# A change to a kernel

A Trainium2 kernel in raw Bass. Each change is traced through the code before it is run; then its result is given, and at the end why.

## The inputs

From the reference program:

~~~python
kernel_name = 'mk_adaln_d1_jaxref_r4_c97d4c'
~~~

The reference program's inputs, by name, type and shape:

~~~text
L0_attn_x: float32 [2, 2048, 256]
L0_attn_rms_mix_w: float32 [256]
L0_attn_rms_ffn_w: float32 [256]
L0_attn_Wg: float32 [256, 256]
L0_attn_bg: float32 [256]
L0_attn_Wv: float32 [256, 256]
L0_attn_bv: float32 [256]
L0_attn_Wd: float32 [256, 256]
L0_attn_bd: float32 [256]
L0_attn_W_gate: float32 [768, 256]
L0_attn_W_up: float32 [768, 256]
L0_attn_W_out: float32 [256, 768]
L0_ffn_router_w: float32 [256, 8]
L0_ffn_w1: float32 [8, 256, 704]
L0_ffn_v1: float32 [8, 256, 704]
L0_ffn_w2: float32 [8, 704, 256]
L0_ffn_bias: float32 [256]
L0_c: float32 [2, 256]
L0_wmod: float32 [256, 1536]
~~~

## The kernel

This version passes the check below. Parts that the changes do not touch are left out, as marked.

~~~python
from contextlib import ExitStack
import numpy as np
import concourse.bass as bass
from concourse import mybir
P = 128
B, S, D = 2, 2048, 256
T = B * S
KD = D // P
BLK = 512
TPB = BLK // P
NBLK = T // BLK
FA = 768
# ... lines 13 to 34 left out
V_BIAS, V_MIX, V_FFN, V_N = 0, 3 * KD, 4 * KD, 5 * KD
TAB_EXPERT, TAB_ROW, TAB_SPLIT, TAB_LOAD, TAB_BEFORE, TAB_BUF, TAB_N = 0, 1, 2, 3, 4, 5, 6
M_S1, M_A1, M_S2, M_A2, M_GBB, M_N = 0, 1, 2, 3, 4, 5
def constants():
# ... lines 39 to 44 left out
    for b in range(B):
# ... lines 46 to 49 left out
    c[:, C_BUF:C_BUF + E] = np.arange(E) % 2 * EXPW
    return c
def on(q):
# ... lines 53 to 61 stand in the diff
        last[u[2]] = u
    return plan
RING_STEP = [
    ("gvd", 0, 0), ("gvd", 0, 1), ("gvd", 0, 2), ("gvd", 0, 3), ("gvd", 0, 4), ("gu", -1, 0), ("gu", -1, 1), ("out", -2, 0),
    ("gvd", 0, 5), ("out", -2, 1), ("gu", -1, 2), ("gu", -1, 3), ("gu", -1, 4), ("gu", -1, 5), ("gu", -1, 6), ("gu", -1, 7),
    ("gu", -1, 8), ("gu", -1, 9), ("gu", -1, 10), ("gu", -1, 11),
]
TP_STEP = [("xn2", -1, 0), ("xn2", -1, 1), ("h2", -3, 0), ("h2", -3, 1), ("state", 0, 0), ("state", 0, 1), ("xn", 1, 0), ("xn", 1, 1)]
def adaln_moe_kernel(nc, x, gvd_t, gu_t, out_t, vecs, cond_t, wmod, bias, router, w13, w2, consts, out):
    RING = 5
# ... lines 72 to 82 left out
    with ctx:
        def sem(name):
            return ctx.enter_context(nc.semaphore(name))
# ... lines 86 to 111 left out
        gu_hi, gu_lo = (at(f"gu_{s}", [P, KD, 2 * FA], F32R) for s in ("hi", "lo"))
# ... lines 113 to 115 left out
        gu_raw = at("gu_raw", [P, KD, 2 * FA], F32, hid_at)
        wmod_sb = at("wmod_sb", [P, KD, 6 * D], F32, hid_at + KD * 2 * FA * 4)
# ... lines 118 to 121 left out
        mod = at("mod", [P, B, M_N, D], F32)
        x_sb = at("x_sb", [P, TPB, D], F32)
        x_again = at("x_again", [P, 2, TPB, D], F32)
        h_sb = at("h_sb", [P, 2, TPB, D], F32)
        xa_sb = at("xa_sb", [P, 2, TPB, D], F32)
        g_raw = at("g_raw", [P, B * 2 * D], F32, place[0])
        xo_sb = at("xo_sb", [P, TPB, D], F32)
        xn_sb = at("xn_sb", [P, TPB, D], F32)
# ... lines 130 to 136 left out
        ct_rep = at("ct_rep", [P, KD * B, P], F32, place[0])
        hT_sb = at("hT_sb", [P, KD, BLK], F32)
        squares = at("squares", [P, TPB, D], F32)
        squares2 = at("squares2", [P, TPB, D], F32)
        vec = at("vec", [P, V_N], F32)
        half_bias = at("half_bias", [P, 3 * KD], F32)
# ... lines 143 to 150 left out
        ones_f = at("ones_f", [P, E], F32)
# ... lines 152 to 157 left out
        rstd = at("rstd", [P, TPB], F32)
        ssq = at("ssq", [P, TPB], F32)
        ms = at("ms", [P, TPB], F32)
        rms = at("rms", [P, TPB], F32)
# ... lines 162 to 199 left out
        ps = ctx.enter_context(nc.psum_tensor("ps", [P, 8, BLK], F32))
        tp = [ps[:, RING, :], ps[:, RING + 1, :]]
        rt = ps[:, RING + 2, :]
# ... lines 203 to 205 left out
        routed = nc.dram_tensor("routed", [ROWS, ROW], F32, kind="Internal").ap()
        xf = x.rearrange("b s d -> (b s) d")
        cn_in, consts_in, vec_in, cond_in = (sem(n) for n in ("cn_in", "consts_in", "vec_in", "cond_in"))
# ... lines 209 to 215 stand in the diff
        x_in = sem("x_in")
        bn, aggr, var_eps, rstd_r = sem("bn"), sem("aggr"), sem("var_eps"), sem("rstd_r")
        xh, h_scaled, h_ready = sem("xh"), sem("h_scaled"), sem("h_ready")
        ssq_r, ms_r, rms_r, xn_r = sem("ssq_r"), sem("ms_r"), sem("rms_r"), sem("xn_r")
        xnT_t, xnT_h, xnT_l = sem("xnT_t"), sem("xnT_h"), sem("xnT_l")
        gvd_mm, gvd_act = sem("gvd_mm"), sem("gvd_act")
        sigmoid_r, xs_r, dec_r, scanned, carried = sem("sigmoid_r"), sem("xs_r"), sem("dec_r"), sem("scanned"), sem("carried")
        sT_t, xa_r = sem("sT_t"), sem("xa_r")
        ssq2_r, ms2_r, rms2_r, xn2_r = sem("ssq2_r"), sem("ms2_r"), sem("rms2_r"), sem("xn2_r")
        xn2T_t, xn2T_h, xn2T_l = sem("xn2T_t"), sem("xn2T_h"), sem("xn2T_l")
        gu_mm = sem("gu_mm")
        sig_r, hf_r, hid_h, hid_l = (sem(n) for n in ("sig_r", "hf_r", "hid_h", "hid_l"))
        out_mm, xo_r = sem("out_mm"), sem("xo_r")
        x_again_in = [sem("x_again_in0"), sem("x_again_in1")]
        xg_r, x1_r = sem("xg_r"), sem("x1_r")
        bn2, aggr2, var_eps2, rstd2_r = sem("bn2"), sem("aggr2"), sem("var_eps2"), sem("rstd2_r")
        xh2, h2_scaled, h2_ready = sem("xh2"), sem("h2_scaled"), sem("h2_ready")
        base_r, base_out = sem("base_r"), sem("base_out")
        hT_t, hT_c = sem("hT_t"), sem("hT_c")
        logit_mm, z_r, exp_r, rank_mm = sem("logit_mm"), sem("z_r"), sem("exp_r"), sem("rank_mm")
        route, chosen_r, slots_r = sem("route"), sem("chosen_r"), sem("slots_r")
        scattered = [sem("scattered0"), sem("scattered1")]
        total_mm, tabs, tab_t, tab_ready = (sem(n) for n in ("total_mm", "tabs", "tab_t", "tab_ready"))
        TABS = 11
        slot_steps, marked = sem("slot_steps"), sem("marked")
        counted, pads_out = sem("counted"), sem("pads_out")
        we_hi, w13_lo, w2_lo, y_mm = sem("we_hi"), sem("w13_lo"), sem("w2_lo"), sem("y_mm")
# ... lines 243 to 273 left out
        def split_w13_hi(act, e, buf, t=None):
# ... lines 275 to 278 left out
            for o, n in PIECES[:2]:
                act.activation(w_moe_hi[:, bass.ds(buf + o, n)], raw[:, bass.ds(buf + o, n)], ACT.Copy).then_inc(we_hi, 1)
        def split_w2_hi(act, e, buf, t=None):
            act.activation(w_moe_hi[:, bass.ds(buf + W13, W2)], raw[:, bass.ds(buf + W13, W2)], ACT.Copy).then_inc(we_hi, 1)
# ... lines 283 to 306 left out
                n = eng.value_load(counts_i[0:1, e:e + 1], min_val=0, max_val=T)
                eng.dma_start(routed[bass.ds(n + e * REGION, P), :], pad_rows[:]).then_inc(pads_out, 16)
        def mark(g):
            return g.tensor_tensor(g_mark[:], cn[:, 0:1], cn[:, 0:1], ALU.add)
        MOD_BANK = {(0, 0): 0, (1, 0): 1, (0, 1): 2, (0, 2): 3, (1, 1): 4, (1, 2): RING + 2}
        def mod_ps(b, n):
            return ps[:, MOD_BANK[b, n // 2], (n % 2) * D:(n % 2 + 1) * D]
        def f32(ap):
            return ap.bitcast(F32)
        block = ctx.enter_context(nc.Block())
        @block.sync
        def _(sp):
            def load_x(q):
                if q >= 1:
                    sp.wait_ge(xh, q)
                sp.dma_start(x_sb[:], xf[bass.ds(q // 2 * BLK + q % 2 * S, BLK), :]
# ... lines 323 to 332 left out
            def load_wmod(n, lo, hi):
                sp.dma_start(wmod_sb[:, :, lo:hi], wmod[:, lo:hi].rearrange("(k p) n -> p k n", p=P)).then_inc(wmod_in[n], 16)
# ... lines 335 to 337 left out
            sp.dma_start(vec[:], vecs).then_inc(vec_in, 16)
# ... lines 339 to 342 left out
            sp.dma_start(gu_raw[:], gu_t.rearrange("(k p) n -> p k n", p=P)).then_inc(raw_in[1], 16)
            sp.dma_start(rw_sb[:], router).then_inc(consts_in, 16)
            sp.dma_start(bias_row[:], bias.partition_broadcast(P)).then_inc(consts_in, 16)
# ... lines 346 to 367 left out
        @block.tensor
        def _(pe):
            def three(dst, a_hi, a_lo, b_hi, b_lo, first, last):
# ... lines 371 to 387 stand in the diff
                kind, c = n % 3, n // 3
                wait_bank(pe, "gvd", q, n)
                if n == 0:
# ... lines 391 to 398 stand in the diff
                               xnT_hi[:, k, :], xnT_lo[:, k, :], k == 0, k == KD - 1)
                mm.then_inc(gvd_mm, 1)
            def state_transposes(q, u):
                pe.wait_ge(carried, (q + 1) * KD)
                wait_transpose(pe, "state", q, u)
                for i in range(2):
                    for c in range(KD):
                        t = (2 * u + i) * P
                        mm = pe.transpose(tp[u][:, i * D + c * P:i * D + (c + 1) * P], sg_sb[:, c, t:t + P], ident)
                mm.then_inc(sT_t, 1)
            def xn2_transposes(q, c):
                pe.wait_ge(xn2_r, q + 1)
                wait_transpose(pe, "xn2", q, c)
                for i in range(TPB):
                    mm = pe.transpose(tp[c][:, i * P:(i + 1) * P], xn2_sb[:, i, c * P:(c + 1) * P], ident)
                mm.then_inc(xn2T_t, 1)
            def gate_up(q, n):
                m, j = n // 2, n % 2
                if n == 0:
                    pe.wait_ge(xn2T_l, (q + 1) * KD)
                if q == 0 and n == 0:
                    pe.wait_ge(w_lo[1], KD)
                wait_bank(pe, "gu", q, n)
                w = slice(j * FA + m * P, j * FA + (m + 1) * P)
                for k in range(KD):
                    mm = three(bank("gu", q, n), gu_hi[:, k, w], gu_lo[:, k, w],
                               xn2T_hi[:, k, :], xn2T_lo[:, k, :], k == 0, k == KD - 1)
                mm.then_inc(gu_mm, 1)
            def ffn_out(q, u):
# ... lines 428 to 432 left out
                for i in range(2):
                    t = slice((2 * u + i) * P, (2 * u + i + 1) * P)
                    for k in range(KFA):
                        mm = three(bank("out", q, u)[:, i * D:(i + 1) * D], hid_hi[:, k, t], hid_lo[:, k, t],
                                   out_hi[:, k, :], out_lo[:, k, :], k == 0, k == KFA - 1)
                mm.then_inc(out_mm, 1)
            def h2_transposes(q, c):
                pe.wait_ge(h2_ready, q + 1)
                wait_transpose(pe, "h2", q, c)
                for i in range(TPB):
                    mm = pe.transpose(tp[c][:, i * P:(i + 1) * P], rows[:, q % 2, i, c * P:(c + 1) * P], ident)
                mm.then_inc(hT_t, 1)
            def router_logits(q):
# ... lines 446 to 449 left out
                for i in range(TPB):
                    for k in range(KD):
                        mm = pe.matmul(logits[:, i, :], hT_sb[:, k, i * P:(i + 1) * P], rw_sb[:, k, :],
                                       start=(k == 0), stop=(k == KD - 1))
                mm.then_inc(logit_mm, 1)
            def rank_tokens(q):
                pe.wait_ge(chosen_r, q + 1)
                for i in range(TPB):
# ... lines 458 to 460 left out
                    mm = pe.matmul(ranks[:, i, :], ones[:], seen_b[:], start=False, stop=True)
                mm.then_inc(rank_mm, 1)
            def step(r):
# ... lines 464 to 500 left out
                if on(r - 1):
                    gate_up(r - 1, 5)
                    gate_up(r - 1, 6)
                    gate_up(r - 1, 7)
                    gate_up(r - 1, 8)
                if on(r + 1):
                    xn_transposes(r + 1, 0)
                    xn_transposes(r + 1, 1)
                if on(r - 1):
                    gate_up(r - 1, 9)
                    gate_up(r - 1, 10)
# ... lines 512 to 523 stand in the diff
            pe.wait_ge(tabs, TABS)
            pe.transpose(tp[0][0:TAB_N, 0:P], tcol2[:], ident).then_inc(tab_t, 1)
        @block.scalar
# ... lines 527 to 534 stand in the diff
                i.then_inc(rows_copied, 1)
            def split_gvd():
                act.wait_ge(vec_in, 16)
                act.wait_ge(raw_in[0], 16)
# ... lines 539 to 568 stand in the diff
                    act.wait_ge(gvd_mm, q * 3 * KD)
                act.activation(xnT_hi[:, c, :], tp[c], ACT.Copy).then_inc(xnT_h, 1)
            def gvd_activation(q, n):
                kind, c = n % 3, n // 3
                if q == 0 and n == 0:
                    act.wait_ge(halved, 1)
                act.wait_ge(gvd_mm, q * 3 * KD + n + 1)
                if q >= 1 and kind == 0:
                    act.wait_ge(sT_t, q * 2)
                if q >= 1 and kind == 1:
                    act.wait_ge(scanned, (q - 1) * KD + c + 1)
                at_column = kind * KD + c
                if kind == 1:
                    act.activation(tv_sb[:, c, :], bank("gvd", q, n), ACT.Tanh,
                                   bias=vec[:, V_BIAS + at_column:V_BIAS + at_column + 1]).then_inc(gvd_act, 1)
                    act.wait_ge(gvd_act, q * 3 * KD + n)
                    act.activation(sg_sb[:, c, :], sg_sb[:, c, :], ACT.Identity, bias=half[:, 0:1], scale=0.5).then_inc(sigmoid_r, 1)
                else:
                    act.activation((sg_sb, None, dec_sb)[kind][:, c, :], bank("gvd", q, n), ACT.Tanh,
                                   bias=half_bias[:, at_column:at_column + 1], scale=0.5).then_inc(gvd_act, 1)
            def middle(q):
                if q >= 1:
                    act.wait_ge(rms2_r, q)
                mean_squares(q, squares2, xa_sb[:, q % 2], xa_r, 2 * q + 2, ssq2, ssq2_r)
            def xn2(q):
                act.wait_ge(rms2_r, q + 1)
                if q >= 1:
                    act.wait_ge(xn2T_t, q * KD)
                for i in range(TPB):
                    a = act.activation(xn2_sb[:, i, :], xa_sb[:, q % 2, i, :], ACT.Copy, scale=rms2[:, i:i + 1])
                a.then_inc(xn2_r, 1)
            def xn2_hi(q, c):
                act.wait_ge(xn2T_t, q * KD + c + 1)
                if c == 0 and q >= 1:
                    act.wait_ge(gu_mm, q * 2 * KFA)
                act.activation(xn2T_hi[:, c, :], tp[c], ACT.Copy).then_inc(xn2T_h, 1)
            def gate_silu(q, m):
                act.wait_ge(gu_mm, q * 2 * KFA + 2 * m + 1)
                if q >= 1 or m >= 2:
                    act.wait_ge(hf_r, q * KFA + m - 1)
                act.activation(sig_sb[:, m % 2, :], bank("gu", q, 2 * m), ACT.Silu).then_inc(sig_r, 1)
            def hidden_hi(q, m):
                act.wait_ge(hf_r, q * KFA + m + 1)
                if m == 0 and q >= 1:
                    act.wait_ge(out_mm, q * 2)
                act.activation(hid_hi[:, m, :], hf_sb[:, m % 2, :], ACT.Copy).then_inc(hid_h, 1)
            def h2_copy(q, c):
# ... lines 616 to 618 left out
                act.activation(hT_sb[:, c, :], tp[c], ACT.Copy).then_inc(hT_c, 1)
# ... lines 620 to 622 left out
            def step(r):
                if on(r):
                    gvd_activation(r, 0)
                if on(r - 1):
                    xn2_hi(r - 1, 0)
                if on(r - 2):
                    hidden_hi(r - 2, 4)
                if on(r):
                    gvd_activation(r, 1)
                if on(r - 1):
                    xn2_hi(r - 1, 1)
                if on(r):
# ... lines 635 to 642 stand in the diff
                    h2_copy(r - 3, 1)
                if on(r):
                    gvd_activation(r, 3)
# ... lines 646 to 653 stand in the diff
                    act.wait_ge(out_mm, NBLK * 2)
                    split_w13_hi(act, 0, 0)
                    split_w2_hi(act, 0, 0)
                if on(r):
                    gvd_activation(r, 5)
                if on(r + 1):
                    front(r + 1)
# ... lines 661 to 665 left out
                if on(r + 1):
                    xn(r + 1)
                if on(r):
                    middle(r)
                if on(r - 1):
                    hidden_hi(r - 1, 2)
                if on(r + 1):
                    xn_hi(r + 1, 0)
# ... lines 674 to 692 stand in the diff
            pad_experts(act, range(1, E, 2))
        @block.vector
        def _(v):
# ... lines 696 to 709 left out
            v.memset(seen[:], 0.0)
            v.memset(seen_b[:], 0.0).then_inc(slots_r, 1)
            v.memset(pad_rows[:], 0.0).then_inc(small_ready, 1)
# ... lines 713 to 748 stand in the diff
            def split_gvd():
                v.wait_ge(w_hi[0], 1)
                for k in range(KD):
                    i = v.scalar_tensor_tensor(gvd_lo[:, k, :], gvd_raw[:, k, :], vec[:, V_MIX + k:V_MIX + k + 1],
                                               f32(gvd_hi[:, k, :]), ALU.mult, ALU.subtract)
                i.then_inc(w_lo[0], 1)
            def split_gu(k):
                v.wait_ge(w_hi[1], k + 1)
                v.scalar_tensor_tensor(gu_lo[:, k, :], gu_raw[:, k, :], vec[:, V_FFN + k:V_FFN + k + 1],
                                       f32(gu_hi[:, k, :]), ALU.mult, ALU.subtract).then_inc(w_lo[1], 1)
            def split_out():
                v.wait_ge(w_hi[2], 1)
                v.tensor_tensor(out_lo[:].rearrange("p k n -> p (k n)"), out_raw[:],
                                f32(out_hi[:].rearrange("p k n -> p (k n)")), ALU.subtract).then_inc(w_lo[2], 1)
# ... lines 763 to 769 left out
            def front_stats(q):
                v.wait_ge(x_in, (q + 1) * 16)
                layer_norm_stats(q, x_sb, stats, mv, bn, aggr)
# ... lines 773 to 779 stand in the diff
                    a = v.scalar_tensor_tensor(h_sb[:, q % 2, i, :], x_sb[:, i, :], mv[:, i, 0:1],
                                               mod[:, q % 2, M_A1, :], ALU.subtract, ALU.mult)
                a.then_inc(xh, 1)
# ... lines 783 to 792 stand in the diff
            def scan(q, c):
                v.wait_ge(gvd_act, q * 3 * KD + 3 * c + 3)
                v.tensor_scalar(dec_sb[:, c, :], dec_sb[:, c, :], 0.499, 0.5, ALU.mult, ALU.add).then_inc(dec_r, 1)
                v.wait_ge(dec_r, q * KD + c + 1)
                v.wait_ge(xs_r, q * KD + c + 1)
                if q >= 1:
                    v.wait_ge(carried, q * KD)
                v.tensor_tensor_scan(sg_sb[:, c, :], dec_sb[:, c, :], tv_sb[:, c, :], carry[:, q % 2, c:c + 1],
                                     ALU.mult, ALU.add).then_inc(scanned, 1)
            def keep_last(q):
                for c in range(KD):
                    v.wait_ge(scanned, q * KD + c + 1)
                    v.tensor_copy(carry[:, q % 2, c:c + 1], sg_sb[:, c, BLK - 1:BLK]).then_inc(carried, 1)
            def add_state(q, u):
                v.wait_ge(sT_t, q * 2 + u + 1)
                t = slice(2 * u, 2 * u + 2)
                v.tensor_tensor(xa_sb[:, q % 2, t, :], tp[u].rearrange("p (i d) -> p i d", d=D),
                                h_sb[:, q % 2, t, :], ALU.add).then_inc(xa_r, 1)
            def xn2_lo(q, c):
                v.wait_ge(xn2T_h, q * KD + c + 1)
                v.tensor_tensor(xn2T_lo[:, c, :], tp[c], f32(xn2T_hi[:, c, :]), ALU.subtract).then_inc(xn2T_l, 1)
            def hidden(q, m):
                v.wait_ge(sig_r, q * KFA + m + 1)
                v.wait_ge(gu_mm, q * 2 * KFA + 2 * m + 2)
                if q >= 1 or m >= 2:
                    v.wait_ge(hid_l, q * KFA + m - 1)
                v.tensor_tensor(hf_sb[:, m % 2, :], bank("gu", q, 2 * m + 1), sig_sb[:, m % 2, :], ALU.mult).then_inc(hf_r, 1)
            def add_ffn(q, u):
# ... lines 821 to 824 left out
                v.tensor_tensor(xo_sb[:, t, :], bank("out", q, u).rearrange("p (i d) -> p i d", d=D),
                                xa_sb[:, q % 2, t, :], ALU.add).then_inc(xo_r, 1)
            def gate_xo(q):
                v.wait_ge(xo_r, (q + 1) * 2)
                v.tensor_tensor(xo_sb[:], xo_sb[:], gates[:, q % 2, 0, :].unsqueeze(1).to_broadcast([P, TPB, D]),
                                ALU.mult).then_inc(xg_r, 1)
# ... lines 831 to 868 left out
            def place_top2(q):
# ... lines 870 to 876 left out
                v.tensor_tensor(rows[:, q % 2, :, D:D + E], chosen[:], pp[:], ALU.mult).then_inc(chosen_r, 1)
# ... lines 878 to 892 left out
            def step(r):
# ... lines 894 to 897 left out
                if on(r - 1):
                    hidden(r - 1, 0)
                if on(r):
# ... lines 901 to 910 stand in the diff
                    add_ffn(r - 2, 0)
                if on(r - 3):
# ... lines 913 to 915 left out
                if on(r):
                    keep_last(r)
                if on(r - 2):
                    gate_xo(r - 2)
                if on(r - 1):
                    hidden(r - 1, 1)
                if on(r):
                    add_state(r, 0)
# ... lines 924 to 931 stand in the diff
                    norm2_stats(r - 2)
                if on(r + 1):
                    xn_lo(r + 1, 0)
# ... lines 935 to 956 stand in the diff
                if on(r - 3):
                    slots(r - 3)
                if r == 9:
                    split_w13_lo(v, 0, 0, pieces=[0])
# ... lines 961 to 969 stand in the diff
            link(v.tensor_copy(counts[:], total))
            v.tensor_copy(counts_i[:], counts[:]).then_inc(counted, 1)
            link(v.tensor_scalar(tiles_f[:], counts[:], 1.0, float(P - 1), ALU.max, ALU.add))
# ... lines 973 to 975 left out
            v.tensor_tensor_scan(tiles_end[:], ones_f[:], tiles_f[:], 0.0, ALU.mult, ALU.add)
# ... lines 977 to 996 left out
        def _(g):
# ... lines 998 to 1001 left out
            def front_rstd(q):
                g.wait_ge(aggr, (q + 1) * TPB)
                g.tensor_tensor(ve[:], mv[:, :, 1], eps_ln[:], ALU.add).then_inc(var_eps, 1)
                g.wait_ge(var_eps, q + 1)
                power(rstd, ve).then_inc(rstd_r, 1)
            def front_rms(q):
                g.wait_ge(ssq_r, q + 1)
                g.tensor_tensor(ms[:], ssq[:], eps_rms[:], ALU.add).then_inc(ms_r, 1)
                g.wait_ge(ms_r, q + 1)
                power(rms, ms).then_inc(rms_r, 1)
            def middle_rms(q):
                g.wait_ge(ssq2_r, q + 1)
                g.tensor_tensor(ms2[:], ssq2[:], eps_rms[:], ALU.add).then_inc(ms2_r, 1)
                g.wait_ge(ms2_r, q + 1)
                power(rms2, ms2).then_inc(rms2_r, 1)
            def gated_value(q, c):
                g.wait_ge(sigmoid_r, q * KD + c + 1)
                g.tensor_tensor(tv_sb[:, c, :], sg_sb[:, c, :], tv_sb[:, c, :], ALU.mult).then_inc(xs_r, 1)
            def hidden_lo(q, m):
                g.wait_ge(hid_h, q * KFA + m + 1)
                g.tensor_tensor(hid_lo[:, m, :], hf_sb[:, m % 2, :], f32(hid_hi[:, m, :]), ALU.subtract).then_inc(hid_l, 1)
            def residual(q):
                g.wait_ge(xg_r, q + 1)
                g.wait_ge(x_again_in[q % 2], (q // 2 + 1) * 16)
                g.tensor_tensor(x_again[:, q % 2], x_again[:, q % 2], xo_sb[:], ALU.add).then_inc(x1_r, 1)
            def norm2_rstd(q):
                g.wait_ge(aggr2, (q + 1) * TPB)
                g.tensor_tensor(ve2[:], mv2[:, :, 1], eps_ln[:], ALU.add).then_inc(var_eps2, 1)
                g.wait_ge(var_eps2, q + 1)
# ... lines 1031 to 1037 stand in the diff
            def pads():
                g.wait_ge(small_ready, 3)
                g.dma_start(routed[E * REGION:ROWS, :], pad_rows[:]).then_inc(scattered[0], 16)
                g.dma_start(out[T:T + P, :], pad_rows[:, 0:D]).then_inc(scattered[1], 16)
# ... lines 1042 to 1051 left out
            def step(r):
                if on(r + 1):
                    front_rstd(r + 1)
                if on(r - 3):
# ... lines 1056 to 1063 stand in the diff
                    gated_value(r, 0)
                if on(r - 2):
                    hidden_lo(r - 2, 5)
                if on(r):
                    gated_value(r, 1)
# ... lines 1069 to 1078 left out
                if on(r - 1):
                    hidden_lo(r - 1, 0)
                if on(r - 2):
                    residual(r - 2)
                if on(r - 1):
                    hidden_lo(r - 1, 1)
                if on(r):
# ... lines 1086 to 1092 stand in the diff
        rows_in = [sem(f"rows_in{n}") for n in range(SLOTS)]
        xT_t, xT_h, xT_l, a_mm, b_mm, gelu_r, hid_r = (sem(n) for n in ("xT_t", "xT_h", "xT_l", "a_mm", "b_mm", "gelu_r", "hid_r"))
        hidT_t, hidT_h, hidT_l, y_r = (sem(n) for n in ("hidT_t", "hidT_h", "hidT_l", "y_r"))
        gate_steps, gates_r, y_sum, added = sem("gate_steps"), sem("gates_r"), sem("y_sum"), sem("added")
        PS_Y, PS_HT, PS_XT = 3, 5, 7
        y_ps = [ps[:, PS_Y, 0:D], ps[:, PS_Y + 1, 0:D]]
        xT_ps = ps[:, PS_XT, 0:KD * P]
# ... lines 1100 to 1154 left out
        def _(pe):
# ... lines 1156 to 1159 left out
            def x_transposes(t):
# ... lines 1161 to 1163 left out
                for k in range(KD):
                    mm = pe.transpose(xT_ps[:, k * P:(k + 1) * P], x_moe[:, t.slot, k * P:(k + 1) * P], ident)
                mm.then_inc(xT_t, 1)
            def first_products(t, e):
                pe.wait_ge(w13_lo, e + 1)
                pe.wait_ge(xT_l, t.v + 1)
                for n, lo, hi in AB:
# ... lines 1171 to 1174 left out
                    for k in range(KD):
                        w = bass.ds((e & 1) * EXPW + (k * 2 * F + lo), hi - lo)
                        mm = three(ps[:, n, 0:hi - lo], xT_moe_hi[:, t.par, k, :], xT_moe_lo[:, t.par, k, :],
# ... lines 1178 to 1180 left out
            def hid_transposes(t):
# ... lines 1182 to 1184 left out
                for k in range(KF):
                    mm = pe.transpose(hidT_ps[:, k * P:(k + 1) * P], hid_moe[:, k * P:(k + 1) * P], ident)
# ... lines 1187 to 1354 left out
~~~

## The check

Each version is built for the chip and then run in the instruction-level simulator with its race detector on. The run must end, and the outputs must be finite and agree with the reference within bounds. A version can fail by a data race, a semaphore race, a deadlock, NaN or inf, wrong values, a read of memory that it has not written, or a refusal by the build. The simulator fills memory that was never written with NaN and refuses most reads of bytes that still belong to an earlier tile. The race detector takes semaphore waits and drains, with what follows from them, as order. Queue order serves between TensorE's matmuls and transposes, except in the row-tile case below; on another engine it does not order a compute instruction's write after an earlier compute instruction's read, whatever the distance. It also counts as data races, when nothing orders them, two engines on one PSUM bank and 32-partition quadrant, reads included; two matmuls from different row tiles of one tiling mode into one bank and quadrant; and two Pool instructions in which different Q7 cores both read or both write the same 16 partitions, the cores being counted from each operand's start partition. A wait on an engine's compute instruction covers its earlier compute instructions. Most reads of SBUF or PSUM bytes last written under another tensor's name are refused, padding included.

## Change 1, to the kernel above

~~~diff
--- before.py
+++ after.py
@@ -53,9 +53,12 @@
     return 0 <= q < NBLK
 def bank_plan(step, banks):
     order = [(kind, r + o, k) for r in range(-2, NBLK + 6) for kind, o, k in step if on(r + o)]
+    order.insert(order.index(("gu", 0, 0)), order.pop(order.index(("gvd", 1, 5))))
     return {u: (n % banks, order[n - banks] if n >= banks else None) for n, u in enumerate(order)}
 def transpose_plan(step):
     order = [(kind, r + o, c) for r in range(-2, NBLK + 6) for kind, o, c in step if on(r + o)]
+    for c in range(KD):
+        order.insert(order.index(("state", 0, 0)), order.pop(order.index(("xn", 1, c))))
     last, plan = {}, {}
     for u in order:
         plan[u] = last.get(u[2])
@@ -209,7 +212,7 @@
         wmod_in, raw_in = [sem(f"wmod_in{n}") for n in range(2)], [sem(f"raw_in{n}") for n in range(3)]
         small_ready, halved = sem("small_ready"), sem("halved")
         cond_act, cond_rep = sem("cond_act"), sem("cond_rep")
-        mod_mm, mod_rows = sem("mod_mm"), sem("mod_rows")
+        mod_mm, mod_rows, first_r = sem("mod_mm"), sem("mod_rows"), sem("first_r")
         w_hi, w_lo = ([sem(f"{n}_{part}") for n in ("gvd_w", "gu_w", "out_w")] for part in ("hi", "lo"))
         rows_copied = sem("rows_copied")
         raw_loaded, LOAD = sem("raw_loaded"), 16 * (2 + P // F_LAST)
@@ -371,17 +374,18 @@
                 pe.matmul(dst, a_hi, b_hi, start=first, stop=False)
                 pe.matmul(dst, a_lo, b_hi, start=False, stop=False)
                 return pe.matmul(dst, a_hi, b_lo, start=False, stop=last)
-            def modulation(b, n):
+            def modulation(b, n, lo, hi):
                 for k in range(KD):
-                    mm = pe.matmul(ps[:, MOD_BANK[b, n], :], ct_rep[:, k * B + b, :],
-                                   wmod_sb[:, k, n * BLK:(n + 1) * BLK], start=(k == 0), stop=(k == KD - 1))
+                    mm = pe.matmul(ps[:, MOD_BANK[b, n], lo:hi], ct_rep[:, k * B + b, :],
+                                   wmod_sb[:, k, n * BLK + lo:n * BLK + hi], start=(k == 0), stop=(k == KD - 1))
                 mm.then_inc(mod_mm, 1)
             def xn_transposes(q, c):
                 if q == 0 and c == 0:
                     pe.wait_ge(cn_in, 16)
-                pe.wait_ge(xn_r, q + 1)
                 wait_transpose(pe, "xn", q, c)
                 for i in range(TPB):
+                    if c == 0 and (q == 0 or i == 0):
+                        pe.wait_ge(xn_r, i + 1 if q == 0 else (q + 1) * TPB)
                     mm = pe.transpose(tp[c][:, i * P:(i + 1) * P], xn_sb[:, i, c * P:(c + 1) * P], ident)
                 mm.then_inc(xnT_t, 1)
             def gvd(q, n):
@@ -391,8 +395,12 @@
                     pe.wait_ge(xnT_l, (q + 1) * KD)
                 if q == 0 and n == 0:
                     pe.wait_ge(w_lo[0], 1)
-                    pe.wait_ge(mod_rows, 3)
+                if q == 0 and n < 2:
+                    pe.wait_ge(first_r, 2 * n + 2)
+                if q == 0 and n == 2:
                     pe.wait_ge(rows_copied, 1)
+                if q == 0 and n == 3:
+                    pe.wait_ge(mod_rows, 1)
                 w = slice(kind * D + c * P, kind * D + (c + 1) * P)
                 for k in range(KD):
                     mm = three(bank("gvd", q, n), gvd_hi[:, k, w], gvd_lo[:, k, w],
@@ -512,12 +520,51 @@
                     gate_up(r - 1, 11)
             pe.wait_ge(cond_rep, 1)
             pe.wait_ge(wmod_in[0], 16)
-            modulation(0, 0)
-            modulation(1, 0)
+            for b in range(B):
+                modulation(b, 0, D, 2 * D)
+                modulation(b, 0, 0, D)
             pe.wait_ge(wmod_in[1], 16)
-            for b, n in [(0, 1), (1, 1), (0, 2), (1, 2)]:
-                modulation(b, n)
-            for r in range(-1, 12):
+            modulation(0, 1, 0, BLK)
+            modulation(1, 1, 0, BLK)
+            xn_transposes(0, 0)
+            xn_transposes(0, 1)
+            modulation(0, 2, 0, BLK)
+            gvd(0, 0)
+            gvd(0, 1)
+            gvd(0, 2)
+            gvd(0, 3)
+            gvd(0, 4)
+            gvd(0, 5)
+            modulation(1, 2, 0, BLK)
+            xn_transposes(1, 0)
+            xn_transposes(1, 1)
+            gvd(1, 0)
+            state_transposes(0, 0)
+            state_transposes(0, 1)
+            gvd(1, 1)
+            gvd(1, 2)
+            gvd(1, 3)
+            gvd(1, 4)
+            xn2_transposes(0, 0)
+            xn2_transposes(0, 1)
+            gvd(1, 5)
+            gate_up(0, 0)
+            gate_up(0, 1)
+            gate_up(0, 2)
+            gate_up(0, 3)
+            gate_up(0, 4)
+            state_transposes(1, 0)
+            state_transposes(1, 1)
+            gate_up(0, 5)
+            gate_up(0, 6)
+            gate_up(0, 7)
+            gate_up(0, 8)
+            xn_transposes(2, 0)
+            xn_transposes(2, 1)
+            gate_up(0, 9)
+            gate_up(0, 10)
+            gate_up(0, 11)
+            for r in range(2, 12):
                 step(r)
             pe.wait_ge(slots_r, NBLK + 1)
             pe.matmul(total, ones[:], seen_b[:], start=True, stop=True).then_inc(total_mm, 1)
@@ -527,8 +574,15 @@
         def _(act):
             act.wait_ge(cond_in, 16)
             act.activation(ct_sig[:], ct[:], ACT.Silu).then_inc(cond_act, 1)
+            def first_rows(b):
+                if b == 0:
+                    act.wait_ge(small_ready, 1)
+                act.wait_ge(mod_mm, 2 * b + 1)
+                act.activation(mod[:, b, M_A1, :], mod_ps(b, 1), ACT.Identity, bias=ones_f[:, 0:1]).then_inc(first_r, 1)
+                act.wait_ge(mod_mm, 2 * b + 2)
+                act.activation(mod[:, b, M_S1, :], mod_ps(b, 0), ACT.Copy).then_inc(first_r, 1)
             def copy_rows():
-                act.wait_ge(mod_mm, 4)
+                act.wait_ge(mod_mm, 6)
                 for b in range(B):
                     act.activation(g_raw[:, (2 * b) * D:(2 * b + 1) * D], mod_ps(b, 2), ACT.Copy)
                     i = act.activation(mod[:, b, M_S2, :], mod_ps(b, 3), ACT.Copy)
@@ -539,30 +593,29 @@
                 for k in range(KD):
                     i = act.activation(gvd_hi[:, k, :], gvd_raw[:, k, :], ACT.Identity, scale=vec[:, V_MIX + k:V_MIX + k + 1])
                 i.then_inc(w_hi[0], 1)
-            def split_gu():
+            def split_gu(k):
                 act.wait_ge(raw_in[1], 16)
-                for k in range(KD):
-                    act.activation(gu_hi[:, k, :], gu_raw[:, k, :], ACT.Identity,
-                                   scale=vec[:, V_FFN + k:V_FFN + k + 1]).then_inc(w_hi[1], 1)
+                act.activation(gu_hi[:, k, :], gu_raw[:, k, :], ACT.Identity,
+                               scale=vec[:, V_FFN + k:V_FFN + k + 1]).then_inc(w_hi[1], 1)
             def split_out():
                 act.wait_ge(raw_in[2], 16)
                 act.activation(out_hi[:].rearrange("p k n -> p (k n)"), out_raw[:], ACT.Copy).then_inc(w_hi[2], 1)
             def mean_squares(q, squares, src, ready, count, dst, done):
-                act.wait_ge(ready, count)
-                for i in range(TPB):
+                for i in range(TPB):
+                    if i == 0 or count == 0:
+                        act.wait_ge(ready, count or i + 1)
                     a = act.activation(squares[:, i, :], src[:, i, :], ACT.Square, scale=D ** -0.5, accum_out=dst[:, i:i + 1])
                 a.then_inc(done, 1)
             def front(q):
                 if q >= 1:
                     act.wait_ge(rms_r, q)
-                mean_squares(q, squares, h_sb[:, q % 2], h_ready, q + 1, ssq, ssq_r)
+                mean_squares(q, squares, h_sb[:, q % 2], h_ready, 0 if q == 0 else (q + 1) * TPB, ssq, ssq_r)
             def xn(q):
                 act.wait_ge(rms_r, q + 1)
                 if q >= 1:
                     act.wait_ge(xnT_t, q * KD)
                 for i in range(TPB):
-                    a = act.activation(xn_sb[:, i, :], h_sb[:, q % 2, i, :], ACT.Copy, scale=rms[:, i:i + 1])
-                a.then_inc(xn_r, 1)
+                    act.activation(xn_sb[:, i, :], h_sb[:, q % 2, i, :], ACT.Copy, scale=rms[:, i:i + 1]).then_inc(xn_r, 1)
             def xn_hi(q, c):
                 act.wait_ge(xnT_t, q * KD + c + 1)
                 if c == 0 and q >= 1:
@@ -635,8 +688,6 @@
                     gvd_activation(r, 2)
                 if on(r - 3):
                     h2_copy(r - 3, 0)
-                if r == -3:
-                    split_gvd()
                 if on(r - 2):
                     hidden_hi(r - 2, 5)
                 if on(r - 3):
@@ -646,8 +697,6 @@
                     gvd_activation(r, 4)
                 if on(r - 1):
                     gate_silu(r - 1, 0)
-                if r == 1:
-                    split_out()
                 if on(r - 3):
                     router_exp(r - 3)
                 if r == 9:
@@ -674,19 +723,61 @@
                     xn_hi(r + 1, 1)
                 if on(r - 1):
                     gate_silu(r - 1, 3)
-                if r == -1:
-                    copy_rows()
                 if on(r):
                     xn2(r)
                 if on(r - 1):
                     hidden_hi(r - 1, 3)
                     gate_silu(r - 1, 4)
-                if r == -1:
-                    split_gu()
                 if on(r - 1):
                     gate_silu(r - 1, 5)
+            first_rows(0)
             split_gvd()
-            for r in range(-1, 11):
+            front(0)
+            first_rows(1)
+            xn(0)
+            xn_hi(0, 0)
+            xn_hi(0, 1)
+            copy_rows()
+            gvd_activation(0, 0)
+            gvd_activation(0, 1)
+            front(1)
+            gvd_activation(0, 2)
+            gvd_activation(0, 3)
+            gvd_activation(0, 4)
+            gvd_activation(0, 5)
+            xn(1)
+            xn_hi(1, 0)
+            xn_hi(1, 1)
+            split_gu(0)
+            split_gu(1)
+            gvd_activation(1, 0)
+            middle(0)
+            gvd_activation(1, 1)
+            xn2(0)
+            gvd_activation(1, 2)
+            gvd_activation(1, 3)
+            xn2_hi(0, 0)
+            xn2_hi(0, 1)
+            gvd_activation(1, 4)
+            gvd_activation(1, 5)
+            gate_silu(0, 0)
+            split_out()
+            front(2)
+            hidden_hi(0, 0)
+            gate_silu(0, 1)
+            gate_silu(0, 2)
+            hidden_hi(0, 1)
+            xn(2)
+            middle(1)
+            hidden_hi(0, 2)
+            xn_hi(2, 0)
+            xn_hi(2, 1)
+            gate_silu(0, 3)
+            xn2(1)
+            hidden_hi(0, 3)
+            gate_silu(0, 4)
+            gate_silu(0, 5)
+            for r in range(2, 11):
                 step(r)
             split_w13_hi(act, 1, EXPW)
             split_w2_hi(act, 1, EXPW)
@@ -713,36 +804,31 @@
             v.wait_ge(cond_act, 1)
             v.tensor_copy(ct_rep[:], ct_sig[:].rearrange("p k b -> p (k b)").unsqueeze(2).to_broadcast([P, KD * B, P]))\
                 .then_inc(cond_rep, 1)
-            v.wait_ge(vec_in, 16)
-            v.tensor_scalar(half_bias[:], vec[:, V_BIAS:V_BIAS + 3 * KD], 0.5, None, ALU.mult).then_inc(halved, 1)
+            def halve_biases():
+                v.wait_ge(vec_in, 16)
+                v.tensor_scalar(half_bias[:], vec[:, V_BIAS:V_BIAS + 3 * KD], 0.5, None, ALU.mult).then_inc(halved, 1)
             def small_constants():
                 v.wait_ge(cn_in, 16)
                 v.tensor_copy(tri[:], cn[:, C_TRI:C_TRI + P])
                 v.tensor_copy(tok_f[:].rearrange("p b i -> p (b i)"), cn[:, C_TOK:C_TOK + B * TPB]).then_inc(small_ready, 1)
                 v.wait_ge(small_ready, 2)
                 v.tensor_copy(pad_rows[:, ROW - 1:ROW], cn[:, C_PAD:C_PAD + 1]).then_inc(small_ready, 1)
-            def first_rows(b):
-                v.wait_ge(mod_mm, b + 1)
-                v.tensor_copy(mod[:, b, M_S1, :], mod_ps(b, 0))
-                v.tensor_scalar(mod[:, b, M_A1, :], mod_ps(b, 1), 1.0, None, ALU.add).then_inc(mod_rows, 1)
-            def last_rows():
-                v.wait_ge(mod_mm, 6)
-                for b in range(B):
-                    v.tensor_scalar(mod[:, b, M_A2, :], mod_ps(b, 4), 1.0, None, ALU.add)
-                    i = v.tensor_copy(g_raw[:, (2 * b + 1) * D:(2 * b + 2) * D], mod_ps(b, 5))
-                i.then_inc(mod_rows, 1)
+            def last_rows(b):
+                v.wait_ge(mod_mm, 7 + b)
+                v.tensor_scalar(mod[:, b, M_A2, :], mod_ps(b, 4), 1.0, None, ALU.add)
+                v.tensor_copy(g_raw[:, (2 * b + 1) * D:(2 * b + 2) * D], mod_ps(b, 5)).then_inc(mod_rows, 1)
             def gate_rows():
                 gf = gates[:].rearrange("p b g d -> p (b g d)")
                 v.wait_ge(consts_in, 32)
                 v.wait_ge(rows_copied, 1)
-                v.wait_ge(mod_rows, 3)
+                v.wait_ge(mod_rows, 2)
                 v.scalar_tensor_tensor(gf, g_raw[:], -1.0, g_raw[:], ALU.mult, ALU.max).then_inc(mod_rows, 1)
                 v.tensor_scalar(g_raw[:], g_raw[:], 0.0, 2.0, ALU.is_ge, ALU.mult).then_inc(mod_rows, 1)
+                v.wait_ge(mod_rows, 4)
+                v.tensor_scalar(gf, gf, 0.25, None, ALU.max).then_inc(mod_rows, 1)
                 v.wait_ge(mod_rows, 5)
-                v.tensor_scalar(gf, gf, 0.25, None, ALU.max).then_inc(mod_rows, 1)
+                v.scalar_tensor_tensor(gf, g_raw[:], -1.0, gf, ALU.add, ALU.mult).then_inc(mod_rows, 1)
                 v.wait_ge(mod_rows, 6)
-                v.scalar_tensor_tensor(gf, g_raw[:], -1.0, gf, ALU.add, ALU.mult).then_inc(mod_rows, 1)
-                v.wait_ge(mod_rows, 7)
                 for b in range(B):
                     i = v.tensor_tensor(mod[:, b, M_GBB, :], gates[:, b, 1, :], bias_row[:], ALU.mult)
                 i.then_inc(mod_rows, 1)
@@ -773,7 +859,7 @@
             def front_centre(q):
                 v.wait_ge(aggr, (q + 1) * TPB)
                 if q < B:
-                    v.wait_ge(mod_rows, q + 1)
+                    v.wait_ge(first_r, 2 * q + 1)
                 else:
                     v.wait_ge(xa_r, (q - 1) * 2)
                 for i in range(TPB):
@@ -783,10 +869,11 @@
             def front_scale(q):
                 v.wait_ge(rstd_r, q + 1)
                 v.wait_ge(xh, q + 1)
-                for i in range(TPB):
-                    a = v.scalar_tensor_tensor(h_sb[:, q % 2, i, :], h_sb[:, q % 2, i, :], rstd[:, i:i + 1],
-                                               mod[:, q % 2, M_S1, :], ALU.mult, ALU.add)
-                a.then_inc(h_ready, 1)
+                if q < B:
+                    v.wait_ge(first_r, 2 * q + 2)
+                for i in range(TPB):
+                    v.scalar_tensor_tensor(h_sb[:, q % 2, i, :], h_sb[:, q % 2, i, :], rstd[:, i:i + 1],
+                                           mod[:, q % 2, M_S1, :], ALU.mult, ALU.add).then_inc(h_ready, 1)
             def xn_lo(q, c):
                 v.wait_ge(xnT_h, q * KD + c + 1)
                 v.tensor_tensor(xnT_lo[:, c, :], tp[c], f32(xnT_hi[:, c, :]), ALU.subtract).then_inc(xnT_l, 1)
@@ -901,10 +988,6 @@
                     scan(r, 0)
                 if on(r - 3):
                     top2(r - 3)
-                if r == -1:
-                    first_rows(1)
-                    split_gvd()
-                    small_constants()
                 if on(r):
                     scan(r, 1)
                 if on(r - 2):
@@ -924,8 +1007,6 @@
                     add_state(r, 1)
                 if on(r + 2):
                     front_stats(r + 2)
-                if r == -1:
-                    last_rows()
                 if on(r - 1):
                     hidden(r - 1, 2)
                 if on(r - 2):
@@ -935,22 +1016,14 @@
                     xn_lo(r + 1, 1)
                 if on(r - 1):
                     hidden(r - 1, 3)
-                if r == 1:
-                    split_out()
                 if on(r - 2):
                     norm2_centre(r - 2)
                 if on(r - 1):
                     hidden(r - 1, 4)
-                if r == 0:
-                    split_gu(1)
                 if on(r - 2):
                     norm2_scale(r - 2)
-                if r == -2:
-                    first_rows(0)
                 if on(r - 1):
                     hidden(r - 1, 5)
-                if r == 0:
-                    split_gu(0)
                 if on(r):
                     xn2_lo(r, 0)
                     xn2_lo(r, 1)
@@ -961,9 +1034,54 @@
                 if on(r + 2):
                     front_centre(r + 2)
                     front_scale(r + 2)
-                if r == 1:
-                    gate_rows()
-            for r in range(-2, 11):
+            front_stats(0)
+            front_centre(0)
+            front_scale(0)
+            halve_biases()
+            split_gvd()
+            front_stats(1)
+            small_constants()
+            xn_lo(0, 0)
+            xn_lo(0, 1)
+            last_rows(0)
+            front_centre(1)
+            front_scale(1)
+            scan(0, 0)
+            scan(0, 1)
+            keep_last(0)
+            xn_lo(1, 0)
+            xn_lo(1, 1)
+            last_rows(1)
+            front_stats(2)
+            add_state(0, 0)
+            add_state(0, 1)
+            split_gu(0)
+            split_gu(1)
+            xn2_lo(0, 0)
+            xn2_lo(0, 1)
+            front_centre(2)
+            front_scale(2)
+            hidden(0, 0)
+            scan(1, 0)
+            scan(1, 1)
+            keep_last(1)
+            hidden(0, 1)
+            add_state(1, 0)
+            add_state(1, 1)
+            front_stats(3)
+            hidden(0, 2)
+            xn_lo(2, 0)
+            xn_lo(2, 1)
+            hidden(0, 3)
+            split_out()
+            hidden(0, 4)
+            hidden(0, 5)
+            xn2_lo(1, 0)
+            xn2_lo(1, 1)
+            front_centre(3)
+            front_scale(3)
+            gate_rows()
+            for r in range(2, 11):
                 step(r)
             v.wait_ge(total_mm, 1)
             link = chain(tabs, 0)
@@ -1031,7 +1149,7 @@
                 power(rstd2, ve2).then_inc(rstd2_r, 1)
             def result_base(q):
                 if q == 0:
-                    g.wait_ge(mod_rows, 8)
+                    g.wait_ge(mod_rows, 7)
                 g.wait_ge(xh2, q + 1)
                 g.wait_ge(x1_r, q + 1)
                 g.tensor_tensor(x_again[:, q % 2], x_again[:, q % 2], row(q % 2, M_GBB), ALU.add).then_inc(base_r, 1)
@@ -1056,8 +1174,6 @@
                     norm2_rstd(r - 3)
                 if on(r - 2):
                     hidden_lo(r - 2, 3)
-                if r == 1:
-                    pads()
                 if on(r - 2):
                     hidden_lo(r - 2, 4)
                 if on(r):
@@ -1086,7 +1202,23 @@
                     middle_rms(r)
                 if on(r - 1):
                     hidden_lo(r - 1, 2)
-            for r in range(-1, 12):
+            front_rstd(0)
+            front_rms(0)
+            front_rstd(1)
+            gated_value(0, 0)
+            front_rms(1)
+            gated_value(0, 1)
+            middle_rms(0)
+            front_rstd(2)
+            pads()
+            gated_value(1, 0)
+            gated_value(1, 1)
+            front_rms(2)
+            hidden_lo(0, 0)
+            hidden_lo(0, 1)
+            middle_rms(1)
+            hidden_lo(0, 2)
+            for r in range(2, 12):
                 step(r)
             for e in range(2):
                 split_w2_lo(g, e, e * EXPW)
~~~

### Trace

1. Hunks in diff order:
- `bank_plan`, `transpose_plan`: move ("gvd",1,5) before ("gu",0,0) and ("xn",1,c) before ("state",0,0).
- Semaphore `first_r` is new.
- PE `modulation(b, n, lo, hi)`: column pieces of a MOD_BANK bank; `xn_transposes` waits `xn_r` per tile at q=0.
- `gvd` at q=0: waits `first_r`, `rows_copied`, `mod_rows` by n.
- PE prologue: steps -1..1 written out by hand.
- ACT: `first_rows` moves here from Vector; `copy_rows` waits `mod_mm` 6; `split_gu(k)`; `h_ready` and `xn_r` count tiles; prologue by hand.
- Vector: `halve_biases`, `last_rows(b)`, `gate_rows` counts less one, `front_centre`/`front_scale` on `first_r`; prologue by hand.
- Pool: `mod_rows` 7 instead of 8; `pads()` moved; prologue by hand.

2. Do the plans match the PE order? At r=1 the ring order has gvd(1,0..4), gu(0,0), gu(0,1), gvd(1,5). The insert index is taken first, and the popped item lies after it, so gvd(1,5) lands directly before gu(0,0). PE issues `gvd(1, 5)` then `gate_up(0, 0)`. For transposes, the first pass gives xn(0,0), xn(0,1), xn(1,0), state(0,0), state(0,1), xn(1,1); the second puts xn(1,1) ahead of state(0,0). PE runs xn 0, xn 1, state 0, xn2 0, state 1, xn 2. They agree.

3. `mod_mm` values. The loop over b issues (0,0) columns 256:512, giving 1; (0,0) columns 0:256, giving 2; (1,0) likewise, giving 3 and 4. Then (0,1) gives 5, (1,1) gives 6, (0,2) gives 7, (1,2) gives 8. `mod_ps(b, 1)` is columns 256:512 of the bank of (b,0), so A1 is complete at 2b+1 and S1 at 2b+2. `copy_rows` at 6 has (0,1) and (1,1); `last_rows(b)` at 7+b has (b,2). The data counts are right.

4. Are the bank accesses ordered too? `MOD_BANK` gives (0,0) bank 0. PE writes `ps[:, 0, 256:512]` and increments `mod_mm` to 1, then goes straight on to `modulation(b, 0, 0, D)`, which writes `ps[:, 0, 0:256]` on all 128 partitions. Between the two calls there is no wait.
On ACT, `act.wait_ge(mod_mm, 2 * b + 1)` passes at 1, and the activation reads `mod_ps(0, 1)`, bank 0 columns 256:512, all four quadrants. The S1 matmuls into bank 0 are exactly what PE is then executing. Nothing makes them wait for ACT, and ACT's wait for 2 comes only after that read. So a TensorE write and a ScalarE read share one bank and quadrant without order.

5. Do disjoint columns save it? The Trainium skill's PSUM page says that a different address in the same bank and quadrant still collides, and that the guard must be by bank and quadrant. The check counts the same. Could the other ACT waits delay the read past `mod_mm` 2? `small_ready` 1 comes from Vector's `pad_rows` memset, with no dependence on PE's second group; `cond_in` is earlier still. Neither orders it. The suspicion stands.

6. The b=1 case repeats it: the ACT wait is 3, and PE writes bank 1 columns 0:256 on its way to 4. ACT runs `split_gvd` and `front(0)` before this, which may separate them in time, but the highest PE value previously awaited is 2, so no order follows.

7. Accumulation bits: the second group's `start` clears bits for the whole bank, but the first group has already ended, and clearing touches no data. The values stay right.

8. Bank reuse by gvd: gvd(0,0..4) take banks 0..4, gvd(0,5) bank 0. Bank 0 waits `first_r` 2, bank 1 waits 4, bank 2 waits `rows_copied` 1, bank 3 waits `mod_rows` 1 from `last_rows(0)`. Bank 4, read by `copy_rows`, is covered by the earlier `rows_copied` wait. Bank 7 of (1,2) is outside the ring.

9. Counters. `h_ready` increments four times per block; `front(0)` waits 1..4 and `front(1)` waits 8. `xn_r` likewise: PE waits 1..4 at q=0, 8 at q=1. `mod_rows`: `last_rows` 1 and 2, `gate_rows` 3 and 4, wait 4, then 5, wait 5, 6, wait 6, 7. Pool waits 7. These close.

10. Deadlock in the prologue? Vector `front_centre(0)` needs `first_r` 1, ACT's first row; `front_scale(0)` needs 2 and Pool's `rstd_r`; ACT `front(0)` follows. `halve_biases` precedes `gvd_activation(0, 0)`'s need. PE issues `modulation(0, 2)` after xn transposes that need `xn(0)` on ACT and `cn_in`, and Vector's `last_rows(0)` comes after `xn_lo(0, 1)`. `modulation(1, 2)` precedes xn_transposes(1), so Vector's later `last_rows(1)` is met. ACT `front(1)` needs `front_scale(1)`, which Vector reaches before `scan(0, 0)`. No cycle appears.

11. Is g_raw overwriting ct_rep while PE reads it? Both name `place[0]`, but g_raw is declared before `xo_sb` and ct_rep before `hT_sb`. Whether `place[0]` advances in `at` is in omitted lines; no finding rests on it.

12. Operands: `first_rows` uses Identity with the [P,1] bias `ones_f[:, 0:1]`, PSUM in and SBUF out, which ScalarE allows. The fill of ones_f is in omitted lines, with the `small_ready` wait placed for it.

13. Weighing: step 4 is met within the first matmuls, on every schedule, since order is absent by construction and the two accesses become ready back to back. Nothing else found comes sooner. The forecast is a data race: the PSUM bank conflict on bank 0 between PE's S1 modulation and ACT's read of the A1 half.

Verdict before the run: it fails with a data race (chance of passing: 4 in 100).

### Result

The version failed with a data race.

~~~text
PsumBankConflict: PSUM bank conflict (core 0): Activation READ(ps) and the earlier PE WRITE(ps) both use PSUM bank 0, partitions 0-31, and nothing orders them: the earlier instruction is PE instruction #4 and engine Activation is only synchronized with PE instructions through #2.
Prior Instruction I-311 :  PE Matmult out=[dt.float32@ps_set:[[4096, 128], [1, 256]]] in=[dt.float32@wmod_sb_78_set+1536:[[3072, 128], [1, 256]], dt.float32@ct_rep_99_set+256:[[512, 128], [1, 128]]] start_tensor_calc=False stop_tensor_calc=True tile_size=(128, 128) tile_position=(0, 0)  update:S[mod_mm]++1
Current Instruction I-2540 : ACT Activation wait:S[mod_mm]>=1 out=[dt.float32@mod_84_set+256:[[2560, 128], [1, 256]]] in=[dt.float32@ps_set+256:[[4096, 128], [1, 256]], dt.float32@ones_f_113_set:[[8, 128], [1, 1]], 1, 0] func=ActivationFunctionType.Identity  update:S[first_r]++1
~~~

## Trying a fix

Step 4 found this fault. PE instruction #4 is I-311, the S1 half of bank 0; Activation's I-2540 waits only for mod_mm 1, synchronized through #2. ACT must wait for the bank's second group, 2 * b + 2. That cures b=1 too, without stalling PE behind front(0).

~~~diff
--- before.py
+++ after.py
@@ -578,7 +578,6 @@
                 if b == 0:
                     act.wait_ge(small_ready, 1)
-                act.wait_ge(mod_mm, 2 * b + 1)
+                act.wait_ge(mod_mm, 2 * b + 2)
                 act.activation(mod[:, b, M_A1, :], mod_ps(b, 1), ACT.Identity, bias=ones_f[:, 0:1]).then_inc(first_r, 1)
-                act.wait_ge(mod_mm, 2 * b + 2)
                 act.activation(mod[:, b, M_S1, :], mod_ps(b, 0), ACT.Copy).then_inc(first_r, 1)
             def copy_rows():
~~~

Both reads of bank b now follow both of its column groups, and gvd(0, 0) and gvd(0, 1) already wait for first_r 2 and 4 before reusing banks 0 and 1. No count changes, and PE reaches mod_mm 2 and 4 without needing ACT's rows, so no cycle arises. What remains is a hidden second fault: the waits and memory placements in left-out lines, now that mod_mm ends at 8 and modulation(1, 2) comes later. Chance of passing: 77 in 100.

The patched version passed the check.

The run confirms that waiting for `2 * b + 2` before both rows of bank b closes the race; the patched version was not run on a chip. The patch cures the fault at its source. It gives up one overlap: the A1 row, and with it `front_centre(0)`, no longer starts while PE fills the S1 half. The b=1 half of the cure was not tested alone, and no other printed place needs mending.

## Why change 1 failed

The deciding rule is in the check and in the Trainium skill's PSUM page: engines must be ordered by bank and quadrant, disjoint columns included. In the passing kernel before the change, one modulation filled the whole bank and Vector waited `mod_mm` b+1, after both halves. A chip would be harmed where the accesses overlap: that page reports `PSUM_COLLISION` and wrong read data for this pairing.

The trace in hindsight. The forecast was right. Step 4 decided it by setting the wait for 1 against the second modulation into the same bank, and step 5 closed the disjoint-column escape.

Step 6's b=1 pair follows from the code. No run shows it separately, and the patched wait covers it as well.

Steps 11 and 12 rested partly on left-out lines (`place[0]`, the fill of `ones_f`). The patched version keeps those uses, so the pass settles them for the check, along with step 10's deadlock question and the orders and counts of steps 2, 3, 8 and 9. The exception is step 3's value `2b+1` for A1, which `first_rows` no longer waits for.

To carry over. When the matmuls that fill a PSUM bank are split so that a reader on another engine can start on the first part, check that the parts lie in different banks or different quadrants. Where they share a bank and quadrant, either the reader waits for the later part's writes, or those writes wait for the reader.
